# A change to a kernel

A Trainium2 kernel in raw Bass. Each change is traced through the code before it is run; then its result is given, and at the end why.

## The inputs

The reference program's inputs, by name, type and shape:

~~~text
x: float32 [3125, 64]
src: int32 [100000]
dst: int32 [100000]
edge_attr_128: float32 [100000, 128]
edge_attr_64: float32 [100000, 64]
edge_type_32: int32 [100000]
L0_gnn_relation_weight: float32 [32, 64, 64]
L0_gnn_res_w1: float32 [64, 64]
L0_gnn_res_w2: float32 [64, 64]
L2_gnn_W_f: float32 [256, 64]
L2_gnn_b_f: float32 [64]
L2_gnn_W_s: float32 [256, 64]
L2_gnn_b_s: float32 [64]
L3_gnn_W1l: float32 [64, 320]
L3_gnn_b1l: float32 [320]
L3_gnn_W1r: float32 [64, 320]
L3_gnn_b1r: float32 [320]
L3_gnn_att1: float32 [5, 64]
L3_gnn_bias1: float32 [64]
L3_gnn_W2l: float32 [64, 320]
L3_gnn_b2l: float32 [320]
L3_gnn_W2r: float32 [64, 320]
L3_gnn_b2r: float32 [320]
L3_gnn_att2: float32 [5, 64]
L3_gnn_bias2: float32 [64]
L3_gnn_Wfc: float32 [64, 64]
L3_gnn_bfc: float32 [64]
~~~

## The kernel

This version passes the check below. Parts that the changes do not touch are left out, as marked.

~~~python
from contextlib import ExitStack, contextmanager
import concourse.bass as bass
from concourse import mybir
P = 128
N, D = 3125, 64
E = 100000
R = 32
H = 5
HD = H * D
DE = 128
NB = N // 125
NR = P * NB
J = 784
EP = P * J
# ... lines 15 to 19 left out
CE = 128
# ... lines 21 to 27 left out
S = NT * TS
# ... lines 29 to 31 left out
EG = 4
CW = P * EG
NC = EP // CW
WN = NB
NWIN = N // WN
WC = WN * H
LP, LQ = 108, 3
LS = LP * LQ
U = 6
FP = 16
assert LS >= NC + NWIN + 1 and LS % (2 * U) == 0 and NC % 2 == 0
WR = P
ZC = D + 2
ZH = H * ZC
TR = ZH + D
KC = 12
XC = 32
XP = 96
NWR = -(-NR // WR)
JX = J + XC
NK = JX // KC
CR, CQ = 112, J // 112
# ... lines 54 to 66 left out
        self.eng, self.sem, self.n, self.turn = eng, sem, 0, None
# ... lines 68 to 73 left out
    def wait(self, at=None):
# ... lines 75 to 79 left out
        self.before, self.each, self.turn = self.n, each, i * each
# ... lines 81 to 83 left out
        self.turn = None
class Space:
# ... lines 86 to 88 left out
    def sb(self, name, shape, dt=f32):
        return self.ctx.enter_context(self.nc.sbuf_tensor(self.own(name), shape, dt))
    def ps(self, name, shape, dt=f32):
        return self.ctx.enter_context(self.nc.psum_tensor(self.own(name), shape, dt))
    def sem(self, name):
        self.sems.append(self.ctx.enter_context(self.nc.semaphore(self.own(name))))
        return self.sems[-1]
# ... lines 96 to 103 left out
def phase(nc):
    with ExitStack() as ctx:
        s = Space(nc, ctx)
        yield s
        with nc.Block() as block:
            @block.gpsimd
            def _(pool):
                pool.dma_reset()
                for sem in s.sems:
                    pool.sem_clear(sem)
def setup(nc, g, a):
# ... lines 115 to 120 left out
    g.ident = g.sb("ident", [P, P])
# ... lines 122 to 125 left out
    with phase(nc) as s:
# ... lines 127 to 134 left out
        cleared = s.sem("cleared")
# ... lines 136 to 138 left out
        rows = s.sem("rows")
        zeroed, zeros = s.sem("zeroed"), s.sem("zeros_stored")
        zerof = s.sb("zerof", [P, D])
        with nc.Block() as block:
# ... lines 143 to 156 left out
            def _(pool):
                pool.memset(edge_rows[:, :], -1).then_inc(cleared, 1)
                pool.memset(zerof[:, :], 0.0).then_inc(zeroed, 1)
                pool.memset(g.x[:, :, :], 0.0).then_inc(cleared, 1)
                pool.memset(ones[:, :], 1.0).then_inc(made, 1)
                pool.memset(g.ident[:, :], 0.0).then_inc(made, 1)
# ... lines 163 to 167 left out
            def _(v):
# ... lines 169 to 187 left out
                v.wait_ge(rows, 1)
# ... lines 189 to 191 left out
            def _(act):
                act.wait_ge(zeroed, 1)
                act.wait_ge(loaded, 6 * 16)
                act.dma_start(g.scanned[EP:EP + P, :], zerof[:, 0:D]).then_inc(zeros, 16)
                act.dma_start(g.peaks[EP:EP + P, :], zerof[:, 0:H]).then_inc(zeros, 16)
                act.wait_ge(zeros, 16 * 2)
            @block.tensor
            def _(pe):
# ... lines 200 to 202 left out
                pe.matmul(psR[:, 1, 0:P], ones[:, :], diag[:, 1, :], start=True, stop=True).then_inc(rows, 1)
# ... lines 204 to 209 left out
def first_tables(nc, g, a):
# ... lines 211 to 215 left out
    with phase(nc) as t:
# ... lines 217 to 227 left out
        last, last_i = t.sb("last", [CR, CQ]), t.sb("last_i", [CR, CQ], i32)
# ... lines 229 to 234 left out
        placed, place_out, place_in, chosen, keys_in, hidden, turned, hidden_out, located, loc_out = (
            t.sem(n) for n in ("placed", "place_out", "place_in", "chosen", "keys_in", "hidden", "turned", "hidden_out",
                               "located", "loc_out"))
# ... lines 238 to 244 left out
        before = t.sb("before", [P, max(SQ, PT) + 1, J], bf16)
# ... lines 246 to 249 left out
        psX = t.ps("psX", [P, 2, 512])
# ... lines 251 to 255 left out
        with nc.Block() as block:
# ... lines 257 to 313 left out
            def _(pe):
                for b in range(NB):
                    pe.transpose(psT[:, b % 2, 0:P], g.x[:, b, :], g.ident[:, :]).then_inc(x_turned, 1)
# ... lines 317 to 350 left out
            def _(act):
                def turn_x(b):
# ... lines 353 to 355 left out
                    act.activation(xT[0:D, b % 2, :], psT[:, b % 2, 0:P], ACT.Copy).then_inc(xT_ready, 1)
                def put_x(b):
                    if b >= 2:
                        act.wait_ge(hpx_out[b % 2], 16 * (b // 2))
                    act.activation(stage[:, b % 2, :, D:2 * D], g.x[:, b, :].unsqueeze(1).to_broadcast([P, R, D]),
                                   ACT.Copy).then_inc(x_put, 1)
                turn_x(0)
                put_x(0)
                for b in range(NB):
                    for h in range(2):
                        act.wait_ge(half_made[h], b + 1)
                        act.activation(stage[:, b % 2, h * (R // 2):(h + 1) * (R // 2), 0:D],
                                       psH[:, h, :].rearrange("p (r e) -> p r e", e=D), ACT.Copy).then_inc(half_out[h], 1)
# ... lines 369 to 380 left out
            def _(v):
# ... lines 382 to 464 left out
                for q in range(SQ):
                    v.wait_ge(cols_turned, q + 1)
                    v.tensor_copy(g.colsT[:, :, :, q * SP:(q + 1) * SP].rearrange("p n e s -> p (n e) s"),
                                  psX[:, q % 2, 0:4 * SP].rearrange("p (m s) -> p m s", m=4)).then_inc(taken, 1)
                v.wait_ge(taken, SQ)
class Tiles:
    GS = 4
    NG = (TS + GS - 1) // GS
    RING = 3
# ... lines 474 to 484 left out
        self.ps = s.ps("psA", [P, self.RING, 512])
# ... lines 486 to 497 left out
    def dve_begin(self, c, v, lane):
# ... lines 499 to 504 left out
        v.tensor_copy(self.unit[:, :], self.g.ident[:, :]).then_inc(self.rows_made, 1)
# ... lines 506 to 530 left out
    def move(self, act, i, r, n):
# ... lines 532 to 535 left out
        act.activation(self.tile[:, r, :, n * self.GS * WD:(n * self.GS + m) * WD],
                       self.bank(r, n)[:, 0:m * TC].rearrange("p (s a) -> p a s", a=NB), ACT.Copy).then_inc(self.moved, 1)
# ... lines 538 to 542 left out
    def sp_end(self, sp, turns):
        for r in range(self.tiles):
            sp.wait_ge(self.stored[r], (turns + 1) * 16)
def relation_rows(nc, g, a):
# ... lines 547 to 554 left out
    with phase(nc) as s:
        rows = s.sb("rows_s", [P, 2, K, 2 * D])
# ... lines 557 to 571 left out
        with nc.Block() as block:
# ... lines 573 to 582 left out
                def turn(i, first, last):
                    for k in range(2):
                        x = i * 2 + k
                        base = nc.values_load_multi_w_load_instructions(
                            g.pair_base[0:1, bass.ds(x * M, M)], engines=[mybir.EngineType.SP], min_val=0, max_val=NR // PN - BP,
                            skip_runtime_bounds_check_because="bounded where the table is made")[1]
                        for m in range(M):
                            n = k * M + m
                            sp.wait_ge(paired, batch(i, n) + 1)
                            sp.dma_start(window[:, n % 2], blocks[:, bass.ds(base[m], BP), 0:D]).then_inc(window_in[n % 2], 16)
                            if m == 2:
                                if not (last and k == 1):
                                    sp.wait_ge(hot_ready, x * M + 1)
                                    load_locs(x + 1, 1 - k)
                            if n == 2 and not first:
                                tiles.store(sp, i - 1, 2)
                            if n == 7:
                                tiles.store(sp, i, 0)
                            if n == 12:
                                tiles.store(sp, i, 1)
                            if m == 4 and not (first and k == 0):
                                store_runs(x - 1, 1 - k)
# ... lines 605 to 648 left out
            def _(act):
# ... lines 650 to 662 left out
                def store_rows(i, k, m):
                    e, part = divmod(m, 2)
# ... lines 665 to 670 left out
                def turn(i, first, last):
                    for n in range(2 * M):
                        k, m = divmod(n, M)
                        if n + 1 < 2 * M:
                            pair_hots(i, n + 1)
                        elif not last:
                            pair_hots(i + 1, 0)
                        for r, part in parts_at[n]:
                            tiles.move(act, i, r, part)
                        if m < 4 and k == 0 and not first:
                            store_rows(i - 1, 1, m)
                        if m < 4 and k == 1:
                            store_rows(i, 0, m)
# ... lines 684 to 716 left out
                def turn(i, last):
                    for n in range(2 * M):
                        runs(i, n)
                        if n in UNIT_AT and not (last and UNIT_AT[n][0] == TB):
                            r, half = UNIT_AT[n]
                            tiles.one_hots(c, v, i * TB + r, half)
# ... lines 723 to 731 left out
def relation_scores(nc, g):
    B, HK = 4, K // 2
    TURNS = NCH // B
    with phase(nc) as s:
        dst_z, ef, t = (s.sb(n, [P, B, K, D]) for n in ("dst_z", "ef", "t_z"))
        sc, sj, rows = s.sb("sc", [P, B, K]), s.sb("sj", [P, J]), s.sb("score_r", [CR, CQ, CE])
        psS = s.ps("psS", [P, 2, 512])
# ... lines 739 to 746 left out
        made, dve, degrees, total, before, sq, sqd = (
            s.sem(n) for n in ("made", "dve", "degrees", "total", "before", "sq", "sqd"))
        each = lambda name: [s.sem(f"{name}{k}") for k in range(B)]
        z_in, ef_in, t_in = (each(n) for n in ("z_in", "ef_in", "t_in"))
        summed, tanh, scaled, reduced, scored, turned, moved, stored, back = (
            s.sem(n) for n in ("summed", "tanh", "scaled", "reduced", "scored", "turned", "moved", "stored", "back"))
# ... lines 753 to 759 left out
        with nc.Block() as block:
            @block.sync
            def _(sp):
# ... lines 763 to 771 left out
                sp.dma_start(g.score_rows[0].rearrange("(q r e) -> r q e", q=CQ, e=CE), rows[:, :, :]).then_inc(stored, 16)
# ... lines 773 to 789 left out
                def turn(i, last):
                    for k in range(B):
                        x = i * B + k
                        act.wait_ge(summed, x + (B + 1))
                        act.activation(ef[:, k], ef[:, k], ACT.Tanh).then_inc(tanh, 1)
                        if not last:
                            load_dst(act, mybir.EngineType.Activation, x + B, k, HK)
# ... lines 797 to 802 left out
            def _(v):
# ... lines 804 to 826 left out
                def reduce(i, k):
# ... lines 828 to 834 left out
                    v.tensor_copy(sj[:, bass.ds(x * K, K)], sc[:, k, :]).then_inc(scored, 1)
                def turn(i, last):
                    for k in range(B):
                        if k + 1 < B:
                            add(i, k + 1)
                        elif not last:
                            add(i + 1, 0)
                        if not last:
                            count(i + 1, k)
                        reduce(i, k)
# ... lines 845 to 920 left out
def carry_over(nc, g, s, heads, first, last, out, combine):
# ... lines 922 to 925 left out
    both = s.ps("ps_carry", [P, 512])
    ps = both[:, 0:2 * P].rearrange("p (n e) -> p n e", n=2)
    pt = both[:, 2 * P:2 * P + 2 * D].rearrange("p (n c) -> p n c", n=2)
    ready, turned, scanned, back, chain = (s.sem(f"carry_{n}") for n in ("ready", "turned", "scanned", "back", "chain"))
    with nc.Block() as block:
# ... lines 931 to 948 left out
        def _(pe):
            pe.transpose(ps[0:heads, 0, :], last, g.ident[:, :])
            pe.transpose(ps[0:heads, 1, :], first, g.ident[:, :]).then_inc(turned, 1)
            pe.wait_ge(scanned, 1)
            pe.transpose(pt[:, 0, 0:heads], left[0:heads, 0:P], g.ident[0:heads, 0:heads])
            pe.transpose(pt[:, 1, 0:heads], right[0:heads, 1:P + 1], g.ident[0:heads, 0:heads]).then_inc(back, 1)
# ... lines 955 to 1018 left out
class Sums:
# ... lines 1020 to 1047 left out
    def turn(self, act, i, k):
        act.wait_ge(self.scanned, i * 2 + k + 3)
        act.wait_ge(self.free[k], i + 1)
        act.activation(self.run[:, k], self.sums[:, k].rearrange("p c j -> p j c"), ACT.Copy).then_inc(self.ready, 1)
# ... lines 1052 to 1063 left out
def weighted_sums(nc, g):
    with phase(nc) as s:
        rows, ws = s.sb("rows", [P, 2, K, D]), s.sb("ws", [P, 2, K])
# ... lines 1067 to 1070 left out
        zero, zeroed, zeros = s.sb("zero_rows", [P, (EP + NR) * D // P // 16]), s.sem("zeroed"), s.sem("zeros_stored")
        with nc.Block() as block:
# ... lines 1073 to 1103 left out
                def turn(i, last):
                    weigh(i, 1)
                    scan(i, 0)
                    if not last:
                        weigh(i + 1, 0)
                    scan(i, 1)
# ... lines 1110 to 1121 left out
            def _(act):
# ... lines 1123 to 1129 left out
                def relay(i, k):
                    x = i * 2 + k
                    act.wait_ge(sums.scanned, x + 1)
                    act.activation(flags[:, k, 0:FP * K].rearrange("p (c j) -> p c j", j=K),
                                   g.contz[:, bass.ds(x * K, K)].unsqueeze(1).to_broadcast([P, FP, K]), ACT.Copy).then_inc(firsts, 1)
                    act.wait_ge(weighted, x + 1)
                    act.activation(sums.msg[:, k], rows[:, k].rearrange("p j c -> p c j"), ACT.Copy).then_inc(relaid, 1)
                def turn(i, last):
                    relay(i, 1)
                    sums.turn(act, i, 0)
                    if not last:
                        relay(i + 1, 0)
                    sums.turn(act, i, 1)
# ... lines 1143 to 1151 left out
class NodeSums:
    EIGHT = 8
    def __init__(self, nc, g, s, out):
        self.g, self.out = g, out
        self.part, self.carried = s.sb("part", [P, NB, D]), s.sb("carried", [P, 2, D])
        carry_over(nc, g, s, D, g.tail[:, :], g.tail[:, :], self.carried[:, :, :], ALU.add)
        self.psK = s.ps("psK", [P, 512])
        self.got_e, self.chain, self.brought, self.kept = s.pool_sem(g, 0), s.sem("chain"), s.sem("brought"), s.sem("kept")
# ... lines 1160 to 1164 left out
    def carries(self, pe):
        for n, bs in enumerate(self.groups):
            if n:
                pe.wait_ge(self.kept, n)
# ... lines 1169 to 1172 left out
    def keep(self, act):
        for n, bs in enumerate(self.groups):
            act.wait_ge(self.brought, n + 1)
            act.activation(self.part[:, bs.start:bs.stop, :].rearrange("p b c -> p (b c)"), self.psK[:, 0:len(bs) * D],
                           ACT.Copy).then_inc(self.kept, 1)
    def add(self, v):
        v.wait_ge(self.got_e, 16 * NB)
        v.wait_ge(self.kept, len(self.groups))
        v.tensor_tensor(self.out[:, :, :], self.out[:, :, :], self.part[:, :, :], ALU.add).then_inc(self.chain, 1)
# ... lines 1182 to 1271 left out
def node_linear(nc, g, srcs, weights, out):
    with phase(nc) as s:
        S, nout = len(srcs), out.shape[3]
# ... lines 1275 to 1278 left out
        turned, ready, made, evac = (s.sem(n) for n in ("turned", "ready", "made", "evac"))
        with nc.Block() as block:
# ... lines 1281 to 1294 left out
            def _(act):
                for b in range(NB):
# ... lines 1297 to 1299 left out
                    act.activation(xT[:, b % 2], psT[:, b % 2, 0:S * P].rearrange("k (s e) -> k s e", s=S),
                                   ACT.Copy).then_inc(ready, 1)
# ... lines 1302 to 1321 left out
def relation_output(nc, g, a, nbh):
    with phase(nc) as s:
# ... lines 1324 to 1327 left out
        ps = s.ps("psw", [D, 2, D])
        loaded, turned, chain, var_ready, std_ready = (s.sem(n) for n in ("loaded", "wturned", "chain", "var", "std"))
# ... lines 1330 to 1368 left out
        self.later, self.last = t.sb("later", [TC, TC]), t.sb("last", [TC, TC])
# ... lines 1370 to 1379 left out
        later, last, mine, equal, cross = self.later, self.last, self.mine, self.equal, self.cross
# ... lines 1381 to 1404 left out
def propagate(nc, g, y, joins, dinv2, steps):
    B, T = 3, 6
# ... lines 1407 to 1409 left out
    with phase(nc) as s:
# ... lines 1411 to 1416 left out
        summed, join_in, joined, kept, scaled, high, trimmed, low, split, done = (
            s.sem(n) for n in ("summed", "join_in", "joined", "kept", "scaled", "high", "trimmed", "low", "split", "y_done"))
# ... lines 1419 to 1421 left out
        with nc.Block() as block:
# ... lines 1423 to 1431 left out
            def _(pe):
# ... lines 1433 to 1444 left out
                def join(step, i, k, first):
                    pe.wait_ge(summed, at(step, i, k) + (B + 1))
                    pe.wait_ge(join_in, at(step, i, k) + 1)
                    if not (first and step == 0):
                        pe.wait_ge(kept, at(step, i, k))
# ... lines 1450 to 1500 left out
            def _(act):
                for k in range(B):
                    act.sem_inc(stored[k], 16)
                for step in range(steps):
                    for q in range(WD + 1):
                        if q < WD:
                            act.wait_ge(scaled, step * WD + q + 1)
                            act.activation(parts[:, chunk(q), 0, :], rest[:, chunk(q)], ACT.Copy).then_inc(high, 1)
                        if q:
                            act.wait_ge(trimmed, step * WD + q)
                            act.activation(parts[:, chunk(q - 1), 1, :], rest[:, chunk(q - 1)], ACT.Copy).then_inc(low, 1)
                    with act.Fori(0, TURNS) as i:
                        for k in range(T):
                            act.wait_ge(joined, at(step, i, k) + 1)
                            act.activation(join_t[:, k % B].unsqueeze(1), joins[:, bass.ds(i * T + k, 1), :, :], ACT.Copy).then_inc(join_in, 1)
                            act.wait_ge(joined, at(step, i, k) + (B + 1))
                            act.wait_ge(stored[k % B], (i * (T // B) + (step * TURNS * (T // B) + k // B)) * 16 + 16)
                            act.activation(run[:, k % B, :], psR[0:TC, k % B, 0:D], ACT.Copy).then_inc(kept, 1)
                            act.wait_ge(kept, at(step, i, k) + 1)
# ... lines 1520 to 1591 left out
def gated_convolution(nc, g, a):
# ... lines 1593 to 1595 left out
    with phase(nc) as s:
# ... lines 1597 to 1599 left out
        both = s.sb("both", [P, 2, K, 2 * D])
# ... lines 1601 to 1604 left out
        gate, core = s.sb("gate", [P, 4, G, D]), s.ps("core", [P, 2, G, D])
# ... lines 1606 to 1613 left out
        turned, both_out, made, logs, low, sig, chained, multiplied = (
            s.sem(n) for n in ("turned", "both_out", "made", "logs", "low", "sig", "chained", "multiplied"))
        grp = lambda i, k, n: i * (2 * NG) + (k * NG + n + 1)
        ahead = 2 * NG
        with nc.Block() as block:
# ... lines 1619 to 1631 left out
                def turn(i, last):
                    load_edges(i, 0)
                    load_starts(i, 1)
                    load_edges(i, 1)
                    if not last:
                        load_starts(i + 1, 0)
                    sums.store(sp, i, 0)
                    sp.wait_ge(sums.stored[0], i * 16 + 16)
                    sp.sem_inc(sums.free[0], 1)
# ... lines 1641 to 1690 left out
            def _(act):
# ... lines 1692 to 1696 left out
                def turn(i, first):
                    for n in range(2 * NG + 2):
                        if n == 4 and not first:
                            sums.turn(act, i - 1, 1)
                            sums.store(act, i - 1, 1)
                        if n == NG + 5:
                            sums.turn(act, i, 0)
                            act.wait_ge(sums.stored[1], i * 16 + 16)
                            act.sem_inc(sums.free[1], 1)
                        if n < 2 * NG:
                            act.wait_ge(turned, grp(i, 0, n) + ahead)
                            act.wait_ge(made, grp(i, 0, n) + (ahead - 2))
                            act.activation(bothT[:, n % 2], psB[:, n % 2], ACT.Copy).then_inc(both_out, 1)
                        if 1 <= n <= 2 * NG:
                            q = n - 1
                            act.wait_ge(made, grp(i, 0, q) + ahead)
                            if q >= 4:
                                act.wait_ge(low, grp(i, 0, q - 4) + 1)
                            act.activation(la[:, q % 4], psZ[:, q % 4], ACT.Abs).then_inc(chained, 1)
                            act.wait_ge(chained, i * (4 * NG) + 2 * q + 1)
                            act.activation(la[:, q % 4], la[:, q % 4], ACT.Exp, scale=-1.0).then_inc(chained, 1)
                            act.wait_ge(chained, i * (4 * NG) + 2 * q + 2)
                            act.activation(la[:, q % 4], la[:, q % 4], ACT.Ln, bias=1.0).then_inc(logs, 1)
                        if n >= 2:
                            q = n - 2
                            act.wait_ge(low, grp(i, 0, q) + 1)
                            act.activation(gate[:, q % 4], gate[:, q % 4], ACT.Exp).then_inc(sig, 1)
# ... lines 1724 to 1758 left out
                def turn(i, last):
                    for n in range(2 * NG + 3):
                        if 0 <= n - 1 < SPR:
                            spread_starts(i, 1, n - 1, SPR)
                        if 0 <= n - NG - 1 < SPR and not last:
                            spread_starts(i + 1, 0, n - NG - 1, SPR)
                        if n >= 3:
                            multiply(i, n - 3)
                        if 1 <= n <= 2 * NG:
                            q = n - 1
                            v.wait_ge(logs, grp(i, 0, q) + 1)
                            if q >= 2:
                                v.wait_ge(multiplied, grp(i, 0, q - 2))
                            v.scalar_tensor_tensor(gate[:, q % 4], psZ[:, q % 4, :, 0:D], 0.0, la[:, q % 4, :, 0:D],
                                                   ALU.min, ALU.subtract)
                            v.scalar_tensor_tensor(core[:, q % 2], psZ[:, q % 4, :, D:2 * D], 0.0, la[:, q % 4, :, D:2 * D],
                                                   ALU.max, ALU.add).then_inc(low, 1)
# ... lines 1776 to 1786 left out
def gat_weights(nc, g, a, layer):
# ... lines 1788 to 1792 left out
    with phase(nc) as t:
        loaded, chain, cleared = t.sem("loaded"), t.sem("chain"), t.sem("cleared")
        att, prod = t.sb("att", [P, H, D]), t.sb("prod_w", [D + 1, H, D])
        with nc.Block() as block:
            @block.sync
            def _(sp):
# ... lines 1799 to 1801 left out
                sp.wait_ge(cleared, 3)
# ... lines 1803 to 1811 left out
            def _(v):
                for w_ in (g.wA, g.wB):
                    v.memset(w_[D:P, :, :], 0.0).then_inc(cleared, 1)
                v.memset(g.wlb[D:P, :], 0.0).then_inc(cleared, 1)
                v.wait_ge(loaded, 8 * 16)
                v.wait_ge(cleared, 3)
# ... lines 1818 to 1826 left out
def window_steps(g, a, t, psW, psT):
# ... lines 1828 to 1831 left out
    before = t.sb("wbefore", [LP, LQ, NC], bf16)
    step, ch, chI = t.sb("wstep", [LP, LQ]), t.sb("wch", [LP, LQ]), t.sb("wchI", [LP, 2, LQ], i32)
    raw, loc = t.sb("wraw", [LP, LQ, CW], i32), t.sb("wloc", [LP, LQ, CW])
    loaded, made, dve, spread, wide, chosen, rows_in, ready, turned, kept, back = (
        t.sem(n) for n in ("loaded", "made", "dve", "spread", "wide", "chosen", "rows_in", "ready", "turned", "kept", "back"))
    got = t.pool_sem(g, 2)
    def sync(sp):
# ... lines 1839 to 1841 left out
        for n in range(2):
            sp.dma_start(g.step_table[n].rearrange("(q p) -> p q", p=LP), chI[:, n, :],
                         allow_slow_non_contiguous=True).then_inc(kept, 16)
        sp.wait_ge(kept, 32)
# ... lines 1846 to 1848 left out
    def prepare(pool):
        pool.memset(ones[:, :], 1.0).then_inc(made, 1)
        pool.iota(iotaI[:, :], pattern=[[1, WN]], base=0, channel_multiplier=0).then_inc(made, 1)
        pool.iota(chunk_i[:, :, :], pattern=[[1, 2], [2, NC // 2]], base=0, channel_multiplier=0).then_inc(made, 1)
# ... lines 1853 to 1909 left out
def edge_tables(g, a, t, psP, psT):
# ... lines 1911 to 1919 left out
    part = t.sb("epart", [P, 1])
# ... lines 1921 to 1926 left out
    upto_out, upto_in, parted, counted, chosen, rows_in, ready, turned, tab, back = (
        t.sem(n) for n in ("upto_out", "upto_in", "parted", "counted", "chosen", "rows_in", "ready", "turned", "tab", "back"))
# ... lines 1929 to 1933 left out
    def sync(sp):
# ... lines 1935 to 1940 left out
        sp.dma_start(upto[:, :], g.upto_row.partition_broadcast(XC)).then_inc(upto_in, 16)
        sp.wait_ge(ready, 1)
        sp.dma_start(g.loc_rows[J:JX, :], locXb[:, :]).then_inc(tab, 16)
        sp.dma_start(g.first_tab[J:JX].rearrange("(p o) -> p o", o=1), homeX_i[:, :]).then_inc(tab, 16)
# ... lines 1945 to 1962 left out
    def tensor(pe):
# ... lines 1964 to 1975 left out
        pe.transpose(psT[:, 4, XC:2 * XC], locX[:, :], g.ident[0:XC, 0:XC]).then_inc(turned, 1)
# ... lines 1977 to 2041 left out
def gat_edges(nc, g, h, selfs):
    G, SLOTS, TB = 4, 3, 3
    TURN = 2 * KC
    NG = TURN // G
    KS = TURN // SLOTS
# ... lines 2047 to 2057 left out
    with phase(nc) as s:
        stage = s.sb("stage_i", [P, SLOTS, KS], i32)
        rows, near = s.sb("rows_p", [P, SLOTS, KS, TR]), s.sb("near", [WR, KC * CE], bf16)
# ... lines 2061 to 2086 left out
        with nc.Block() as block:
            @block.sync
            def _(sp):
# ... lines 2090 to 2102 left out
                def store(i, k, last):
# ... lines 2104 to 2106 left out
                    sp.dma_start(g.x_src.rearrange("(j p) c -> p j c", p=P)[:, bass.ds(i * TURN + k * KS, KS), :],
                                 rows[:, k, :, ZH:TR]).then_inc(stored[k], 16)
# ... lines 2109 to 2165 left out
                def turn(i, early):
                    for n, (kind, m) in enumerate(EARLY if early else LATE):
                        if kind:
                            lo, hi = SELF[m]
                            if m == 0:
                                pe.wait_ge(joined, 1)
                            pe.wait_ge(prod, unit(i, n, early))
                            for b in range(lo, hi):
                                last = pe.matmul(psZ[:, n % 2, b - lo, 0:ZH], hT[:, i * SB + b:NR:NB], flat(g.wB[:, :, :]),
                                                 start=True, stop=True)
                            last.then_inc(made, 1)
                            continue
                        k, c = divmod(m, HALF)
                        if c == 0:
                            at = pick((i * 2 + k) * KC)
                            pe.wait_ge(hot_made, i * 2 + k + 3)
                        pe.wait_ge(prod, unit(i, n, early))
                        for j in range(G):
                            col = c * G + j
                            for q in range(3):
                                last = pe.matmul(psZ[:, n % 2, j, 0:ZH], hot[:, k, col * CE:(col + 1) * CE],
                                                 parts[:, bass.ds(at[col], 1), q, :].rearrange("p o c -> p (o c)"),
                                                 start=q == 0, stop=q == 2)
                        last.then_inc(made, 1)
# ... lines 2190 to 2194 left out
            def _(act):
                act.sem_inc(hot_made, 2)
                for t in range(0, len(batches), 2):
                    act.wait_ge(n_turned, t + 1)
                    act.activation(*turned_rows(t), ACT.Copy).then_inc(hT_by[0], 1)
                for w in range(0, NWR, 2):
# ... lines 2201 to 2203 left out
                    act.activation(tab[:, w % TB, :], psZ[:, 0, w % 4, 0:ZH], ACT.Copy).then_inc(tab_by[0], 1)
                def high(w):
                    act.wait_ge(n_dest, w + 1)
                    act.activation(parts[:, w, 0, :], psZ[:, 1, w % 4, 0:ZH], ACT.Copy).then_inc(n_high, 1)
                high(0)
                for w in range(NWR):
# ... lines 2210 to 2212 left out
                    act.activation(parts[:, w, 1, :], psZ[:, 1, w % 4, 0:ZH], ACT.Copy).then_inc(n_mid, 1)
                def turn(i, early):
                    for k in range(2):
                        act.wait_ge(locs_in[k], i * 16 + 16)
                        act.wait_ge(hot_made, i * 2 + k + 2)
                        act.activation(near[:, :], locs[:, k, :], ACT.Abs, bias=g.node_lane[:, 0:1], scale=-1.0).then_inc(neared, 1)
                        act.wait_ge(neared, i * 2 + k + 1)
                        if early:
                            act.wait_ge(made, i * EACH + (EARLY.index((0, k * HALF + HALF - 1)) + 1))
                        else:
                            act.wait_ge(made, i * NG + (MORE + EACH - NG + (k + 1) * HALF))
                        act.activation(hot[:, k, :], near[:, :], ACT.Relu, bias=1.0, scale=-1.0).then_inc(hot_made, 1)
# ... lines 2225 to 2229 left out
            def _(v):
# ... lines 2231 to 2256 left out
                def add(i, n, m, early):
# ... lines 2258 to 2262 left out
                    v.tensor_tensor(here, here, rows[:, slot, at * G:(at + 1) * G, 0:ZH], ALU.add).then_inc(added, 1)
# ... lines 2264 to 2274 left out
                def reduce(i, n, kind, m, early):
# ... lines 2276 to 2280 left out
                    else:
                        out = g.sj[:, :, bass.ds(i * TURN + m * G, G)].rearrange("p h j -> p j h")
                    v.wait_ge(prod, unit(i, n, early) + 2)
                    v.tensor_reduce(out, lz[:, n % 2, 0:size, :].rearrange("p g (h c) -> p g h c", c=ZC), X, ALU.add).then_inc(scored, 1)
                def turn(i, early):
                    order = EARLY if early else LATE
                    for n, (kind, m) in enumerate(order):
                        if not kind:
                            add(i, n, m, early)
                        if n:
                            reduce(i, n - 1, *order[n - 1], early)
                        product(i, n, kind, m, early)
                    reduce(i, len(order) - 1, *order[-1], early)
                v.sem_inc(scored, 2)
                with v.Fori(0, ST) as i:
                    turn(i, True)
# ... lines 2297 to 2303 stand in the diff
        ends, carried = s.sb("ends", [P, 2, H]), s.sb("carried", [P, 2, H])
        pen = s.sb("pen", [P, 3, J])
        chain = s.sem("chain")
        with phase(nc) as t:
            sxT, rowsE = t.sb("sxT", [XP, H, CE]), t.sb("rowsE", [CR, H, CQ, CE])
            psX, psS = t.ps("psX", [P, 2, 512]), t.ps("psS", [P, 4, 512])
            masked, turned, extra, merged, moved, cleared = (
                t.sem(n) for n in ("masked", "x_turned", "extra", "merged", "moved", "sx_cleared"))
            stored, back = ([t.sem(f"{n}{h}") for h in range(H)] for n in ("e_stored", "e_back"))
            with nc.Block() as block:
                @block.gpsimd
                def _(pool):
                    pool.memset(sxT[:, :, :], 0.0).then_inc(cleared, 1)
                @block.vector
                def _(v):
                    c = Chain(v, chain)
                    for h in range(H):
                        v.tensor_tensor(g.sj[:, h, :], g.sj[:, h, :], g.mask[:, :], ALU.mult).then_inc(masked, 1)
# ... lines 2322 to 2324 left out
                    for h in range(H):
                        v.wait_ge(back[h], 16)
                        c.link(v.tensor_tensor_scan(run[:, 0, :], pen[:, 0, :], g.score[:, h, :], -BIG, ALU.add, ALU.max))
                        c.link(v.tensor_tensor(run[:, 1, :], run[:, 0, :], g.isend[:, :], ALU.mult))
                        c.link(v.tensor_tensor_scan(total[:, h, ::-1], g.notend[:, ::-1], run[:, 1, ::-1], 0.0, ALU.mult, ALU.add))
                        c.mark(v.tensor_copy(ends[:, 0, h:h + 1], total[:, h, 0:1]))
# ... lines 2331 to 2343 stand in the diff
                            out = psS[0:CR, n % 4, (q % 4) * CE:(q % 4 + 1) * CE]
                            pe.matmul(out, g.sj[:, h, q * CR:(q + 1) * CR], g.ident[:, :], start=True, stop=False)
                            last = pe.matmul(out, g.merge[:, q * CR:(q + 1) * CR], sxT[:, h, :], start=False, stop=True)
                        last.then_inc(merged, 1)
# ... lines 2348 to 2358 stand in the diff
                                       ACT.Copy).then_inc(moved, 1)
                @block.sync
                def _(sp):
                    def load(h):
                        sp.wait_ge(stored[h], 16)
                        sp.dma_start(g.score[:, h, :], g.score_rows[h].rearrange("(p j) -> p j", p=P)).then_inc(back[h], 16)
                    for h in range(H):
                        sp.wait_ge(moved, 2 * h + 2)
                        sp.dma_start(g.score_rows[h].rearrange("(q r e) -> r q e", q=CQ, e=CE), rowsE[:, h]).then_inc(stored[h], 16)
                        if h:
                            load(h - 1)
                    load(H - 1)
                    for h in range(H):
# ... lines 2372 to 2378 stand in the diff
                @block.vector
                def _(v):
                    def right(h):
                        v.wait_ge(lefts, h + 1)
# ... lines 2383 to 2397 left out
                def _(pool):
                    for h in range(H):
                        pool.wait_ge(rights, h + 1)
                        pool.tensor_copy(peaks[:, :, h], total[:, h, :]).then_inc(copied, 1)
                @block.scalar
                def _(act):
                    for h in range(H):
                        act.wait_ge(shifted, h + 1)
                        act.activation(weight[:, :, h], g.score[:, h, :], ACT.Exp).then_inc(exped, 1)
                @block.sync
                def _(sp):
                    rows = lambda t: t.rearrange("(p j) h -> p (j h)", p=P)
# ... lines 2410 to 2419 stand in the diff
        A, part = s.sb("A", [P, 2, U * EG, WC]), s.sb("part_w", [D + 1, 2, U * WC])
        hot = s.ps("hotw", [P, 2, U * EG, WN])
        ps = s.ps("ps_steps", [P, 2, 2, 512])
        two = lambda name: [s.sem(f"{name}{k}") for k in range(2)]
# ... lines 2424 to 2430 stand in the diff
        slot = lambda k, j: ps[0:D + 1, k, j // 4, (j % 4) * WC:(j % 4 + 1) * WC]
        pick = lambda engine, n, at: nc.values_load_multi_w_load_instructions(
            g.steps[0:1, n, bass.ds(at, 2 * U)], engines=[engine], min_val=0, max_val=NC - 1 if n == 0 else NWIN * WC,
            skip_runtime_bounds_check_because="clamped where the table is made")[1]
        def load_x(eng, k, j, at):
            eng.dma_start(xs[:, k, j, :, 0:D],
                          g.x_src[0:EP, :].rearrange("(c p e) d -> c p e d", p=P, e=EG)[bass.ds(at, 1)].rearrange("o p e d -> (o p) e d")
                          ).then_inc(got_x[k], 16)
        with nc.Block() as block:
            @block.sync
            def _(sp):
# ... lines 2442 to 2448 stand in the diff
                        sp.wait_ge(stepped[k], i + 1)
                        for j in range(OWN):
                            load_x(sp, k, j, at[k * U + j])
                load_weights(0)
                sp.wait_ge(ready, 1)
# ... lines 2454 to 2459 stand in the diff
            def _(act):
                act.sem_inc(copied, 2)
                def lay(x, k, at):
                    act.wait_ge(weighed, x + 1)
                    for j in range(U):
                        act.activation(aw[:, k, j, :].unsqueeze(1), weights[:, bass.ds(at[k * U + j], 1), :], ACT.Copy).then_inc(laid, 1)
                def copy(i, k):
                    act.wait_ge(stepped[k], i + 2)
                    act.wait_ge(added, i * (2 * U) + (k + 1) * U)
                    act.activation(part[:, k, 0:4 * WC], ps[0:D + 1, k, 0, 0:4 * WC], ACT.Copy)
                    act.activation(part[:, k, 4 * WC:U * WC], ps[0:D + 1, k, 1, 0:(U - 4) * WC], ACT.Copy).then_inc(copied, 1)
                def turn(i, first):
                    at = pick(mybir.EngineType.Activation, 0, i * (2 * U))
                    for k in range(2):
                        lay(i * 2 + k, k, at)
                        if first:
                            continue
                        copy(i - 1, k)
                        for j in range(OWN, U):
                            load_x(act, k, j, at[k * U + j])
                act.wait_ge(ready, 1)
                at = pick(mybir.EngineType.Activation, 0, 0)
                for k in range(2):
                    act.wait_ge(stepped[k], 1)
                    for j in range(OWN, U):
                        load_x(act, k, j, at[k * U + j])
# ... lines 2486 to 2493 stand in the diff
            @block.gpsimd
            def _(pool):
                pool.memset(xs[:, :, :, :, D:D + 1], 1.0).then_inc(ready, 1)
                pool.memset(acc[:, :], 0.0).then_inc(cleared, 1)
                pool.sem_inc(added, 2 * U)
                pool.wait_ge(cleared, 1)
                def turn(i):
                    at = pick(mybir.EngineType.Pool, 1, i * (2 * U))
                    for k in range(2):
                        pool.wait_ge(copied, i * 2 + k + 3)
                        for j in range(U):
# ... lines 2505 to 2518 stand in the diff
            @block.tensor
            def _(pe):
                for k in range(2):
                    pe.sem_inc(stepped[k], 1)
                with pe.Fori(0, turns) as i:
# ... lines 2524 to 2533 left out
            def _(v):
# ... lines 2535 to 2546 left out
                def turn(i, last):
                    for k in range(2):
                        weigh(i, k)
                        if not (last and k == 1):
                            v.wait_ge(weighed, i * 2 + k + 2)
                            mark(i * 2 + k + 1, 1 - k)
                mark(0, 0)
                with v.Fori(0, turns - 1) as i:
                    turn(i, False)
                turn(turns - 1, True)
                v.wait_ge(weighed, 2 * turns + 2)
def gat_output(nc, g, acc, peak, selfs, out):
    BANKS, RING, LAG = 8, 4, 2
    with phase(nc) as s:
        den, w = s.sb("den", [P, NB, H]), s.sb("w_node", [P, 4, NB, H])
        prod, own, part = s.sb("prod", [P, RING, HD]), s.sb("own", [P, RING, HD]), s.sb("part", [P, NB, D])
        xl = s.sb("xl", [P, NB, ZH])
        xl_in = [s.sem(f"xl_in{n}") for n in range(NB // 5)]
        ps = s.ps("ps_out", [P, BANKS, 512])
        turned, cleared, chain, ready, exped, made, weighed = (
            s.sem(n) for n in ("den_in", "cleared", "chain", "ready", "exped", "made", "weighed"))
# ... lines 2568 to 2572 left out
        with nc.Block() as block:
# ... lines 2574 to 2588 left out
            def _(act):
                act.wait_ge(cleared, 1)
                act.dma_start(flat(den[0:NWIN]), acc[D:D + 1, 0:NWIN * WC].rearrange("o (w f) -> o w f", f=WC)).then_inc(turned, 16)
# ... lines 2592 to 2611 left out
            def _(v):
                c = Chain(v, chain)
                v.memset(den[:, :, :], 0.0).then_inc(cleared, 1)
                c.link(v.tensor_tensor(peak[:, :, :], peak[:, :, :], g.pen_node[:, :].unsqueeze(2).to_broadcast([P, NB, H]), ALU.add))
                c.link(v.tensor_tensor(m, peak[:, :, :], selfs[:, :, :], ALU.max))
                c.mark(v.tensor_tensor(r, peak[:, :, :], m, ALU.subtract))
# ... lines 2618 to 2629 left out
                for n in range(NB + LAG):
                    if n < NB:
# ... lines 2632 to 2634 left out
                        v.tensor_tensor(heads(prod[0:NWIN, n % RING, :]), heads(ps[0:NWIN, n % BANKS, 0:HD]), over(r[0:NWIN, n, :]),
                                        ALU.mult).then_inc(weighed, 1)
                    if n >= LAG:
                        b = n - LAG
                        v.wait_ge(joined, b + 1)
                        v.tensor_reduce(part[:, b, :], prod[:, b % RING, :].rearrange("p (h c) -> p c h", h=H), X,
                                        ALU.add).then_inc(reduced, 1)
                v.wait_ge(reduced, NB)
                c.link(v.tensor_tensor(part[:, :, :], part[:, :, :], g.bias[:, :].unsqueeze(1).to_broadcast([P, NB, D]), ALU.add))
                c.link(v.tensor_scalar(out[:, :, :], part[:, :, :], 0.0, None, ALU.max))
def gat_layer(nc, g, a, layer, h, out):
    with phase(nc) as s:
        g.layer = s
        gat_weights(nc, g, a, layer)
# ... lines 2649 to 2661 stand in the diff
    g = Space(nc, ExitStack())
    def scratch(name, shape):
        return nc.dram_tensor(name, shape, f32, kind="Internal").ap()
    g.hpx = scratch("hpx", (NR * R, 2 * D))
    g.x_src = scratch("x_src", (JX * P, D))
    g.scanned = scratch("scanned", (EP + P, D))
# ... lines 2668 to 2670 left out
    g.start_rows = scratch("start_rows", (EP + NR, D))
    g.peaks = scratch("peaks", (EP + P, H))
    g.edge_weight = scratch("edge_weight", (EP, H))
    g.node_rows, g.score_rows = scratch("node_rows", (NR, TR)), scratch("score_rows", (H, EP))
    g.upto_row = scratch("upto_row", (J,))
    g.loc_rows = nc.dram_tensor("loc_rows", (JX, CE), u8, kind="Internal").ap()
    g.first_tab = nc.dram_tensor("first_tab", (JX,), i32, kind="Internal").ap()
    g.step_table = nc.dram_tensor("step_table", (2, LS), i32, kind="Internal").ap()
    g.key_rows = nc.dram_tensor("key_rows", (J, CE), i32, kind="Internal").ap()
    g.rank_row, g.rank_tab = scratch("rank_row", (J,)), nc.dram_tensor("rank_tab", (J,), i32, kind="Internal").ap()
    g.pair_same, g.pair_group = scratch("pair_same", (NP,)), nc.dram_tensor("pair_group", (NP,), i32, kind="Internal").ap()
    g.pair_locs = nc.dram_tensor("pair_locs", (NP, CE), u8, kind="Internal").ap()
    g.dst_runs, g.t_rows, g.ef_rows = scratch("dst_runs", (P, NP, D)), scratch("t_rows", (P, J * D)), a["ef"]
    with g.ctx:
# ... lines 2685 to 2688 left out
        with phase(nc) as s:
            g.score = s.sb("score", [P, 1, J])
            with phase(nc) as t:
# ... lines 2692 to 2701 left out
        g.srcT, g.mask = g.sb("srcT", [P, JX], i32), g.sb("mask", [P, JX])
        g.merge, g.firsts = g.sb("merge", [XP, J]), g.sb("firsts", [1, JX], i32)
# ... lines 2704 to 2777 left out
~~~

## The check

Each version is built for the chip and then run in the instruction-level simulator with its race detector on. The run must end, and the outputs must be finite and agree with the reference within bounds. A version can fail by a data race, a semaphore race, a deadlock, NaN or inf, wrong values, a read of memory that it has not written, or a refusal by the build. The simulator fills memory that was never written with NaN and refuses most reads of bytes that still belong to an earlier tile.

## Change 1, to the kernel above

~~~diff
--- before.py
+++ after.py
@@ -2297,7 +2297,7 @@
                 with v.Fori(ST, NK // 2) as i:
                     turn(i, False)
                 v.wait_ge(scored, (NK // 2) * NG + MORE + 2)
-def gat_peaks(nc, g):
+def gat_peaks(nc, g, peaks):
     PIECES = 2 * H
     with phase(nc) as s:
         run, total = s.sb("run", [P, 2, J]), s.sb("total", [P, H, J])
@@ -2331,13 +2331,17 @@
                         c.link(v.tensor_copy(ends[:, 1, h:h + 1], total[:, h, J - 1:J]))
                 @block.tensor
                 def _(pe):
-                    for h in range(H):
+                    def turn_extra(h):
                         pe.wait_ge(masked, h + 1)
-                        last = pe.transpose(psX[0:XC, h // 4, (h % 4) * CE:(h % 4 + 1) * CE], g.sj[:, h, J:JX], g.ident[:, :])
-                    last.then_inc(turned, 1)
-                    pe.wait_ge(extra, 2)
+                        pe.transpose(psX[0:XC, h // 4, (h % 4) * CE:(h % 4 + 1) * CE], g.sj[:, h, J:JX],
+                                     g.ident[:, :]).then_inc(turned, 1)
+                    turn_extra(0)
                     for n in range(PIECES):
                         h, part = divmod(n, 2)
+                        if part == 0:
+                            if h + 1 < H:
+                                turn_extra(h + 1)
+                            pe.wait_ge(extra, h + 1)
                         if n >= 4:
                             pe.wait_ge(moved, n - 3)
                         for q in range(4 * part, min(4 * part + 4, CQ)):
@@ -2348,11 +2352,14 @@
                 @block.scalar
                 def _(act):
                     act.wait_ge(cleared, 1)
-                    act.wait_ge(turned, 1)
-                    act.activation(sxT[0:XC, 0:4, :], psX[0:XC, 0, :].rearrange("x (h e) -> x h e", h=4), ACT.Copy).then_inc(extra, 1)
-                    act.activation(sxT[0:XC, 4, :], psX[0:XC, 1, 0:CE], ACT.Copy).then_inc(extra, 1)
+                    def keep_extra(h):
+                        act.wait_ge(turned, h + 1)
+                        act.activation(sxT[0:XC, h, :], psX[0:XC, h // 4, (h % 4) * CE:(h % 4 + 1) * CE], ACT.Copy).then_inc(extra, 1)
+                    keep_extra(0)
                     for n in range(PIECES):
                         h, part = divmod(n, 2)
+                        if part == 0 and h + 1 < H:
+                            keep_extra(h + 1)
                         lo, hi = (0, 4) if part == 0 else (4, CQ)
                         act.wait_ge(merged, n + 1)
                         act.activation(rowsE[:, h, lo:hi, :].rearrange("r q e -> r (q e)"), psS[0:CR, n % 4, 0:(hi - lo) * CE],
@@ -2372,7 +2379,7 @@
                         sp.wait_ge(back[h], 16)
         carry_over(nc, g, s, H, ends[:, 0, :], ends[:, 1, :], carried[:, :, :], ALU.max)
         with phase(nc) as t:
-            peaks, weight = t.sb("peaks_e", [P, J, H]), t.sb("weight_e", [P, J, H])
+            weight = t.sb("weight_e", [P, J, H])
             lefts, rights, shifted, copied, exped, kept = (
                 t.sem(n) for n in ("lefts", "rights", "shifted", "copied", "exped", "kept"))
             with nc.Block() as block:
@@ -2410,10 +2417,9 @@
                     sp.wait_ge(exped, H)
                     sp.dma_start(rows(g.edge_weight), weight[:, :, :].rearrange("p j h -> p (j h)")).then_inc(kept, 16)
                     sp.wait_ge(copied, H)
-                    sp.dma_start(rows(g.peaks[0:EP, :]), peaks[:, :, :].rearrange("p j h -> p (j h)")).then_inc(kept, 16)
-                    sp.wait_ge(kept, 32)
-def gat_sums(nc, g, acc, peak):
-    PIECE, AHEAD, OWN = 28, 2, 4
+                    sp.wait_ge(kept, 16)
+def gat_sums(nc, g, acc, peak, peaks):
+    PIECE, AHEAD, OWN, LATER = 28, 2, 4, 6
     with phase(nc) as s:
         xs, aw = s.sb("xs", [P, 2, U, EG, 80]), s.sb("aw", [P, 2, U, EG * H])
         weights = s.sb("weights", [P, NC, EG * H])
@@ -2424,7 +2430,8 @@
         got_x, stepped = two("x_in"), two("stepped")
         ready, marked, weighed, copied, added, laid = (
             s.sem(n) for n in ("ready", "marked", "weighed", "copied", "added", "laid"))
-        cleared, piece_in = s.sem("cleared"), [s.sem(f"weights_in{n}") for n in range(2)]
+        cleared, peaks_out = s.sem("cleared"), s.sem("peaks_out")
+        piece_in = [s.sem(f"weights_in{n}") for n in range(3)]
         got_p = s.pool_sem(g, 0)
         turns = LS // (2 * U)
         assert NC % PIECE == 0 and 2 * U * AHEAD <= PIECE
@@ -2442,7 +2449,7 @@
                 def load_weights(n):
                     sp.dma_start(weights[:, n * PIECE:(n + 1) * PIECE, :],
                                  g.edge_weight.rearrange("(c p e) h -> p c (e h)", p=P, e=EG)[:, n * PIECE:(n + 1) * PIECE, :]
-                                 ).then_inc(piece_in[min(n, 1)], 16)
+                                 ).then_inc(piece_in[min(n, 2)], 16)
                 def turn(i):
                     at = pick(mybir.EngineType.SP, 0, i * (2 * U))
                     for k in range(2):
@@ -2454,6 +2461,8 @@
                 turn(0)
                 for n in range(1, NC // PIECE):
                     load_weights(n)
+                sp.dma_start(g.peaks[0:EP, :].rearrange("(p j) h -> p (j h)", p=P),
+                             peaks[:, :, :].rearrange("p j h -> p (j h)")).then_inc(peaks_out, 16)
                 with sp.Fori(1, turns) as i:
                     turn(i)
             @block.scalar
@@ -2486,8 +2495,11 @@
                 act.wait_ge(piece_in[0], 16)
                 for n in range(AHEAD):
                     turn(n, n == 0)
-                act.wait_ge(piece_in[1], (NC // PIECE - 1) * 16)
-                with act.Fori(AHEAD, turns) as i:
+                act.wait_ge(piece_in[1], 16)
+                for n in range(AHEAD, 2 * AHEAD):
+                    turn(n, False)
+                act.wait_ge(piece_in[2], (NC // PIECE - 2) * 16)
+                with act.Fori(2 * AHEAD, turns) as i:
                     turn(i, False)
                 for k in range(2):
                     copy(turns - 1, k)
@@ -2505,14 +2517,17 @@
                             here = acc[0:D + 1, bass.ds(at[k * U + j], WC)]
                             pool.wait_ge(added, i * (2 * U) + k * U + (j + 2 * U))
                             pool.tensor_tensor(here, here, part[:, k, j * WC:(j + 1) * WC], ALU.add).then_inc(added, 1)
+                with pool.Fori(0, LATER) as i:
+                    turn(i)
+                pool.wait_ge(peaks_out, 16)
                 for n in range(NB // 2):
-                    turn(n)
+                    turn(LATER + n)
                     for b in (2 * n, 2 * n + 1):
                         pool.indirect_dma_start(peak[:, b, :], None, g.peaks,
                                                 bass.IndirectOffsetOnAxis(g.idxEnd[:, b:b + 1], 0)).then_inc(got_p, 16)
                 pool.indirect_dma_start(peak[:, NB - 1, :], None, g.peaks,
                                         bass.IndirectOffsetOnAxis(g.idxEnd[:, NB - 1:NB], 0)).then_inc(got_p, 16)
-                with pool.Fori(NB // 2, turns) as i:
+                with pool.Fori(LATER + NB // 2, turns) as i:
                     turn(i)
                 pool.wait_ge(added, LS + 2 * U)
                 pool.wait_ge(got_p, 16 * NB)
@@ -2649,13 +2664,13 @@
         selfs, peak = s.sb("selfs", [P, NB, H]), s.sb("peak", [P, NB, H])
         with phase(nc) as t:
             g.sj = t.sb("sj", [P, H, JX])
+            peaks = g.sj[:, :, :].rearrange("p h j -> p (h j)")[:, 0:J * H].rearrange("p (j h) -> p j h", h=H)
             gat_edges(nc, g, h, selfs)
             with phase(nc) as u:
                 g.score = u.sb("score", [P, H, J])
-                gat_peaks(nc, g)
-        with phase(nc) as t:
+                gat_peaks(nc, g, peaks)
             acc = t.sb("acc", [P, (NWIN + 1) * WC])
-            gat_sums(nc, g, acc, peak)
+            gat_sums(nc, g, acc, peak, peaks)
             gat_output(nc, g, acc, peak, selfs, out)
 def build(nc, a, out):
     Space.used = {}
~~~

### Trace

**Step 1. The diff, in order.**
- `gat_peaks` gains a parameter `peaks`.
- PE: five transposes with one `turned` increment become `turn_extra(h)`, one increment per head. Head h+1 is turned before `wait_ge(extra, h + 1)`. Touches `psX`, `masked`, `turned`, `extra`.
- ACT: two copies from `psX` become five `keep_extra(h)`, writing `sxT[0:XC, h]` and incrementing `extra`.
- `peaks_e` is dropped. The store of `g.peaks` leaves `gat_peaks`, and `kept` is waited to 16.
- `gat_sums`: `LATER = 6`, `peaks_out`, and three `piece_in` semaphores.
- SP: weight pieces go to `min(n, 2)`, and the peaks store follows piece 6.
- ACT: turns 2 and 3 are unrolled behind `piece_in[1]`, the rest behind `piece_in[2]`.
- Pool: a loop over 0..5, then `peaks_out`, static turns 6..17 with gathers, and a loop from 18.
- `gat_layer`: `peaks` is a view of `g.sj`; `acc`, `gat_sums` and `gat_output` move inside the phase that owns `g.sj`.

**Step 2. Counts of the per-head chain.**
`masked` rises to 5 and `turn_extra(h)` waits for h+1. `turned` rises to 5 and `keep_extra(h)` waits for h+1. `extra` rises to 5 and PE waits for h+1 before head h's matmuls.
First trip: PE turns heads 0 and 1 and waits `extra` 1. ACT keeps head 0, keeps head 1, then waits `merged` 1. Head 1's turn needs nothing from ACT, so nothing blocks.
Middle, n=4 (h=2): PE turns head 3, waits `extra` 3, then `moved` 1. ACT keeps head 2 at n=2 and moves piece 0 at n=0, both reachable.
Last, n=8 (h=4): no turn; `extra` 5 comes from `keep_extra(4)` at ACT's n=6, before its `merged` 7 wait. PE has issued pieces up to 7 by then. No cycle exists.

**Step 3. Do the matmuls see complete `sxT`?**
The matmul for head h reads `sxT[:, h, :]`, 96 partitions. Rows 32..95 are the memset zeros, rows 0..31 come from `keep_extra(h)`. ACT waits `cleared` first, and PE waits `extra` h+1. The bytes are written and ordered.

**Step 4. Which banks of `psX` are in use together?**
`psX` is [P, 2, 512] fp32, so each middle index is one 2 KiB bank. With CE=128, heads 0..3 lie in bank 0 at columns 0, 128, 256 and 384. Head 4 lies in bank 1. All use partitions 0..31, one quadrant.
PE runs `turn_extra(0)`, then at n=0 `turn_extra(1)`, and only after that `pe.wait_ge(extra, h + 1)`. ACT runs `keep_extra(0)` after `turned` 1.
Thus PE's transpose into bank 0, columns 128..255, and ACT's read of bank 0, columns 0..127, can both be ready after the first transpose.

**Step 5. Does another wait separate them?**
Before writing head 1, PE waits only `masked` 2. That comes from VectorE's multiply, whose printed loop takes nothing from ACT. `moved` is waited only for n >= 4 and after the turn. `cleared` comes from Pool and can delay ACT's read further.
No edge leads from `keep_extra(0)` to transpose 1, and none leads from transpose 1 to the start of `keep_extra(0)`, which waits for only one increment.
The next pair repeats it. `turn_extra(2)` at n=2 follows a wait of `extra` 1, while `keep_extra(1)` raises `extra` to 2. `turn_extra(3)` at n=4 follows `extra` 2, while `keep_extra(2)` raises it to 3. Only `turn_extra(4)` goes to the other bank.
The Trainium skill's PSUM page says a TensorE write and a ScalarE read in one bank and quadrant at once collide even on disjoint columns, and asks for guarding by bank × quadrant. The old code satisfied that, since one increment came after all five transposes and PE then waited for both reads.

**Step 6. Could typical timing hide it?**
VectorE needs roughly 0.9 µs for 816 fp32 elements, so head 0's copy may end before `masked` 2. That is a likelihood, not an order, and ACT may also be held by `cleared`. A detector that follows semaphore order finds the pair unordered; one that needs overlap in time might not.

**Step 7. The `peaks` view.**
`g.sj` holds 5×816 = 4080 floats per partition; the view takes 3920 and fits. Its stride of 5 floats for `peaks[:, :, h]` matches the old tensor.
PE's printed reads of `g.sj` end in the earlier block, before Pool's copies. Lines 2383–2397 are left out, so no claim rests on them. SP waits `copied` H before `gat_peaks` ends, and the new store reads the view later. The owning phase outlives `gat_sums`, so the bytes remain held.

**Step 8. `g.peaks` in DRAM.**
SP stores with `peaks_out` +16. Pool waits 16 after turn 5 and before the first gather. SP's store stands before its loop and needs nothing from Pool's later turns. That closes both the ordering and the deadlock question.

**Step 9. Pool turns.**
`turns` = 324/12 = 27. Loops cover 0..5, 6..17 and 18..26, each once. Gathers: 12×2+1 = 25 = NB, matching `got_p` 16·NB. The `copied` and `added` formulas take the real turn number.

**Step 10. Weight pieces.**
NC = 196, so there are 7 pieces. Semaphores receive 16, 16 and 80, and the last wait is 5·16 = 80. Turns 2 and 3 use steps 24..47. If the chunk number never exceeds the step number, as the kept assertion implies, they need chunks up to 47, inside the 56 loaded. The filling of the table is left out.

**Step 11. Space.**
`gat_sums` now also holds 16320 bytes of `g.sj`. The visible parts are 63000 for `acc` and 62000 for its tensors, 141320 in all against about 212992. The persistent total cannot be formed; no refusal is shown.

**Step 12. Weighing.**
Deferred store, aliasing, turn split and piece counts close. The remaining fault is the unordered PE write and ACT read in bank 0 of `psX`, met first at heads 0 and 1. The forecast is a PSUM bank conflict reported as a data race; the doubt is whether the detector needs real overlap.

Verdict before the run: it fails with a data race (chance of passing: 27 in 100).

### Result

The version failed with a data race.

~~~text
PsumBankConflict: PSUM bank conflict (core 0): PE WRITE(psX_2) and the earlier Activation READ(psX_2) both use PSUM bank 0, partitions 0-31, and nothing orders them: the earlier instruction is Activation instruction #3253 and engine PE is only synchronized with Activation instructions through #3252.
Prior Instruction I-23821 : ACT Activation wait:S[x_turned_2]>=1 out=[dt.float32@sxT_set:[[640, 32], [1, 128]]] in=[dt.float32@psX_2_set:[[1024, 32], [1, 128]], 0, 1, 0] func=ActivationFunctionType.Copy  update:S[extra]++1
Current Instruction I-23729 :  PE Matmult wait:S[masked]>=2 out=[dt.float32@psX_2_set+128:[[1024, 32], [1, 128]]] in=[dt.float32@ident_set:[[128, 128], [1, 128]], dt.float32@sj_2_set+1600:[[4080, 128], [1, 32]]] start_tensor_calc=True stop_tensor_calc=True is_transpose=True tile_size=(128, 32) tile_position=(0, 0)  update:S[x_turned_2]++1
~~~

## Trying a fix

Steps 4 and 5 found it: Activation #3253 is head 0's read under `x_turned_2` >= 1; PE's `masked` >= 2 write at `psX_2` +128 is head 1. PE is synchronized only through #3252. Alternating heads between the two banks lets the existing `extra` waits suffice.

~~~diff
--- before.py
+++ after.py
@@ -2334,5 +2334,5 @@
                     def turn_extra(h):
                         pe.wait_ge(masked, h + 1)
-                        pe.transpose(psX[0:XC, h // 4, (h % 4) * CE:(h % 4 + 1) * CE], g.sj[:, h, J:JX],
+                        pe.transpose(psX[0:XC, h % 2, 0:CE], g.sj[:, h, J:JX],
                                      g.ident[:, :]).then_inc(turned, 1)
                     turn_extra(0)
@@ -2355,5 +2355,5 @@
                     def keep_extra(h):
                         act.wait_ge(turned, h + 1)
-                        act.activation(sxT[0:XC, h, :], psX[0:XC, h // 4, (h % 4) * CE:(h % 4 + 1) * CE], ACT.Copy).then_inc(extra, 1)
+                        act.activation(sxT[0:XC, h, :], psX[0:XC, h % 2, 0:CE], ACT.Copy).then_inc(extra, 1)
                     keep_extra(0)
                     for n in range(PIECES):
~~~

Head h+1 now goes to the other bank while head h is copied. Its bank was last read for head h-1, and PE has already waited for `extra` h before that turn. The columns are reused under the same order, and no count or space total changes. The remaining risk is a second fault later, in the `peaks` view or `gat_sums`, where left-out lines limit the argument; the printed counts there close. Chance of passing: 87 in 100.

The patched version passed the check.

The pass confirms that the existing waits suffice once neighbouring heads use different banks, and it reached no second fault in the `peaks` view or `gat_sums` (the patched version was not run on a chip). This is a cure: no wait or bank is added, and head h+1 can still be turned while head h is copied. Moving `pe.wait_ge(extra, h + 1)` ahead of the turn would also order the pair, but would give up that overlap.

## Why change 1 failed

The deciding rule is that a TensorE write and a ScalarE read of one PSUM bank and quadrant need an order between them, even on disjoint columns. It comes from the message and from the PSUM page of the Trainium skill, which measures such collisions with error 1004 and wrong read data. Before the change, one `turned` increment followed all five transposes, and PE then waited for both copies. A chip can report that error or read wrong data when the two overlap in time, which need not happen in every run (chip not run).

The trace in hindsight. Step 5 decided it: it followed the waits and found no edge between the copy of one head and the turn of the next. Recounted: 4080 and 3920 floats, 27 turns, 25 gathers, seven pieces with 80 on the last semaphore, 141320 bytes; these hold.

The result settles the doubt in step 6: a probable gap in time did not save the pair, because the check asks for an order. The patched version keeps the `peaks` view, the late store and the split turns, which supports steps 7 to 11 in the simulator. Step 10 assumed the contents of the step table, and step 7 left lines 2383–2397 open.

To carry over. When one increment after a batch of PSUM writes is split so that a reader can start per item, check by bank and quadrant, not by column, that each later TensorE write and each read of an earlier item are ordered, either way round, or use different banks or quadrants.
